# A change to a kernel

A Trainium2 kernel in Tile for eight cores. Each change is traced through the code before it is run; then its result is given, and at the end why.

## The inputs

From the reference program:

~~~python
kernel_name = 'mk_hybrid_d1_jaxref_r8_16f0fa'
~~~

The reference program's inputs, by name, type and shape, before any split over the cores:

~~~text
L0_attn_a_x: bfloat16 [8, 512, 128]
L0_attn_a_in_proj_w: bfloat16 [512, 128]
L0_attn_a_sel_proj_w: bfloat16 [2072, 128]
L0_attn_a_out_proj_w: bfloat16 [128, 512]
L0_attn_a_A_log: bfloat16 [8]
L0_attn_a_dt_bias: bfloat16 [8]
L0_attn_a_rms_weight: bfloat16 [512]
L0_attn_b_in_proj_w: bfloat16 [384, 128]
L0_attn_b_in_proj_b: bfloat16 [384]
L0_attn_b_out_proj_w: bfloat16 [128, 128]
L0_attn_b_out_proj_b: bfloat16 [128]
L0_ffn_weight: bfloat16 [128, 128]
L0_ffn_alpha: bfloat16 [1]
L0_ffn_bias: bfloat16 [128]
~~~

## The kernel

This version passes the check below.

~~~python
import math
import concourse.tile as tile
from concourse import mybir
F32 = mybir.dt.float32
BF16 = mybir.dt.bfloat16
AF = mybir.ActivationFunctionType
OP = mybir.AluOpType
AX = mybir.AxisListType
MM = OP.mult
NPE = 2
LAG = 3
def input_shard_spec() -> dict[str, tuple]:
    return {"L0_attn_a_x": (("core_a", "core_b", "hbm"), None, None)}
def kernel(tc: tile.TileContext, ins: dict, outs: list) -> None:
    nc = tc.nc
    V, S, G, T, Y = nc.vector, nc.scalar, nc.gpsimd, nc.tensor, nc.sync
    out = outs[0]
    x = ins["L0_attn_a_x"]
    win = ins["L0_attn_a_in_proj_w"]
    wsel = ins["L0_attn_a_sel_proj_w"]
    wout = ins["L0_attn_a_out_proj_w"]
    with (
        tc.sbuf_pool(name="sb", bufs=1) as sb,
        tc.sbuf_pool(name="wk", bufs=3) as wk,
        tc.psum_pool(name="pA", bufs=1) as pA,
        tc.psum_pool(name="pF", bufs=1) as pF,
        tc.psum_pool(name="pB", bufs=2) as pB,
        tc.psum_pool(name="pC", bufs=2) as pC,
        tc.psum_pool(name="pD", bufs=2) as pD,
    ):
        def ps(pool, shape, dtype=F32, name="p"):
            return pool.tile(shape, dtype, name=name, tag="p")
        S.preload_act_table_set("natural_log_exp_and_others")
        xa = sb.tile([128, 4, 128], BF16, name="xa")
        Y.dma_start(out=xa[:], in_=x[0].rearrange("(c p) d -> p c d", p=128))
        ws_n = sb.tile([24, 128], BF16, name="ws_n")
        Y.dma_start(out=ws_n[:], in_=wsel[2048:2072, :])
        dtb = sb.tile([128, 8], BF16, name="dtb")
        G.dma_start(out=dtb[:], in_=ins["L0_attn_a_dt_bias"][:].partition_broadcast(128))
        alog = sb.tile([128, 8], BF16, name="alog")
        G.dma_start(out=alog[:], in_=ins["L0_attn_a_A_log"][:].partition_broadcast(128))
        wu_n = sb.tile([128, 4, 128], BF16, name="wu_n")
        Y.dma_start(out=wu_n[:], in_=win.rearrange("(p b) d -> p b d", b=4))
        wc = sb.tile([128, 4, 2, 128], BF16, name="wc")
        wb = sb.tile([128, 4, 2, 128], BF16, name="wb")
        for hh in range(2):
            pr = slice(hh * 64, hh * 64 + 64)
            Y.dma_start(out=wc[pr], in_=wsel[1024:2048, :].rearrange("(g k i j) d -> k i g j d", k=2, i=64, j=2)[hh])
            Y.dma_start(out=wb[pr], in_=wsel[0:1024, :].rearrange("(g k i j) d -> k i g j d", k=2, i=64, j=2)[hh])
        wo_n = sb.tile([128, 4, 128], BF16, name="wo_n")
        Y.dma_start(out=wo_n[:], in_=wout.rearrange("o (b p) -> o b p", p=128))
        xr = sb.tile([128, 4, 128], BF16, name="xr")
        Y.dma_start(out=xr[:], in_=x[0].rearrange("(p c) d -> p c d", c=4))
        wf_n = sb.tile([128, 128], BF16, name="wf_n")
        Y.dma_start(out=wf_n[:], in_=ins["L0_ffn_weight"][:, :])
        rmsw = sb.tile([128, 512], BF16, name="rmsw")
        Y.dma_start(out=rmsw[:], in_=ins["L0_attn_a_rms_weight"][:].partition_broadcast(128))
        vecs = sb.tile([4, 128], BF16, name="vecs")
        Y.dma_start(out=vecs[0:3], in_=ins["L0_attn_b_in_proj_b"].rearrange("(a b) -> a b", b=128))
        Y.dma_start(out=vecs[3:4], in_=ins["L0_attn_b_out_proj_b"].rearrange("(a b) -> a b", b=128))
        alpha = sb.tile([128, 1], BF16, name="alpha")
        Y.dma_start(out=alpha[:], in_=ins["L0_ffn_alpha"][:].partition_broadcast(128))
        fbias = sb.tile([128, 128], BF16, name="fbias")
        Y.dma_start(out=fbias[:], in_=ins["L0_ffn_bias"][:].partition_broadcast(128))
        bo_b = sb.tile([128, 128], BF16, name="bo_b")
        Y.dma_start(out=bo_b[:], in_=ins["L0_attn_b_out_proj_b"][:].partition_broadcast(128))
        wqkv_n = sb.tile([128, 3, 128], BF16, name="wqkv_n")
        Y.dma_start(out=wqkv_n[:], in_=ins["L0_attn_b_in_proj_w"].rearrange("(b p) d -> p b d", b=3))
        wbo_n = sb.tile([128, 128], BF16, name="wbo_n")
        Y.dma_start(out=wbo_n[:], in_=ins["L0_attn_b_out_proj_w"][:, :])
        onesb = sb.tile([128, 128], BF16, name="onesb")
        V.memset(onesb[:], 1.0)
        eps5 = sb.tile([128, 1], F32, name="eps5")
        V.memset(eps5[:], 1e-5)
        eps6 = sb.tile([128, 1], F32, name="eps6")
        V.memset(eps6[:], 1e-6)
        toff = sb.tile([128, 2, 32], F32, name="toff")
        V.memset(toff[:, 0], 0.0)
        V.memset(toff[:, 1], 0.25)
        TTa = sb.tile([128, 4, 128], BF16, name="TTa")
        V.memset(TTa[:], 0.0)
        TTb = sb.tile([128, 4, 128], BF16, name="TTb")
        V.memset(TTb[:], 0.0)
        idb = sb.tile([128, 128], BF16, name="idb")
        G.affine_select(out=idb[:], in_=onesb[:], pattern=[[-1, 128]], compare_op=OP.is_equal,
                        fill=0.0, base=0, channel_multiplier=1)
        tri = sb.tile([128, 128], BF16, name="tri")
        G.affine_select(out=tri[:], in_=onesb[:], pattern=[[1, 128]], compare_op=OP.is_ge,
                        fill=0.0, base=0, channel_multiplier=-1)
        sh1 = sb.tile([128, 128], BF16, name="sh1")
        G.affine_select(out=sh1[:], in_=onesb[:], pattern=[[-1, 128]], compare_op=OP.is_equal,
                        fill=0.0, base=-1, channel_multiplier=1)
        sh2 = sb.tile([128, 128], BF16, name="sh2")
        G.affine_select(out=sh2[:], in_=onesb[:], pattern=[[-1, 128]], compare_op=OP.is_equal,
                        fill=0.0, base=127, channel_multiplier=128)
        um = sb.tile([128, 128], BF16, name="um")
        zerob = sb.tile([128, 128], BF16, name="zerob")
        V.memset(zerob[:], 0.0)
        G.affine_select(out=um[:], in_=zerob[:], pattern=[[1, 128]], compare_op=OP.is_ge,
                        fill=-30000.0, base=0, channel_multiplier=-1)
        blk0 = sb.tile([128, 16], BF16, name="blk0")
        G.affine_select(out=blk0[:], in_=onesb[:, 0:16], pattern=[[-8, 16]], compare_op=OP.is_ge,
                        fill=0.0, base=0, channel_multiplier=1)
        blk = sb.tile([128, 16], BF16, name="blk")
        G.affine_select(out=blk[:], in_=blk0[:], pattern=[[8, 16]], compare_op=OP.is_ge,
                        fill=0.0, base=7, channel_multiplier=-1)
        oht = sb.tile([128, 8], BF16, name="oht")
        V.tensor_tensor(out=oht[:], in0=idb[:, 0:8], in1=idb[:, 8:16], op=OP.add)
        ohd = sb.tile([128, 8], BF16, name="ohd")
        V.tensor_copy(ohd[:, 0:1], oht[:, 0:1])
        V.tensor_tensor(out=ohd[:, 1:8], in0=oht[:, 1:8], in1=oht[:, 0:7], op=OP.subtract)
        def ln_stats(src):
            st = wk.tile([128, 4, 6], F32, name="bnst")
            mv = wk.tile([128, 4, 2], F32, name="bnmv")
            for c in range(4):
                V.bn_stats(out=st[:, c], in_=src[:, c])
            for c in range(4):
                V.bn_aggr(out=mv[:, c], in_=st[:, c])
            lnv = wk.tile([128, 4], F32, name="lnv")
            S.activation(lnv[:], mv[:, :, 1], AF.Ln, bias=eps5[:])
            rs = wk.tile([128, 4], F32, name="rs")
            S.activation(rs[:], lnv[:], AF.Exp, scale=-0.5)
            return mv, rs
        def layernorm(src, dst):
            mv, rs = ln_stats(src)
            nm = wk.tile([128, 4], F32, name="nm")
            V.scalar_tensor_tensor(out=nm[:], in0=mv[:, :, 0], scalar=-1.0, in1=rs[:], op0=MM, op1=MM)
            for c in range(4):
                if c < 2:
                    V.tensor_scalar(out=dst[:, c], in0=src[:, c], scalar1=mv[:, c, 0:1],
                                    scalar2=rs[:, c:c + 1], op0=OP.subtract, op1=MM)
                else:
                    S.activation(dst[:, c], src[:, c], AF.Identity, bias=nm[:, c:c + 1], scale=rs[:, c:c + 1])
        def transpose4(src, pool):
            p = ps(pool, [128, 4, 128], BF16)
            for c in range(4):
                T.transpose(p[:, c], src[:, c], idb[:])
            return p
        def sm(name, shape=(128, 4, 8), dt=F32):
            return sb.tile(list(shape), dt, name=name)
        bc8 = lambda t: t[:].unsqueeze(1).to_broadcast([128, 4, 8])
        WT = {k: sb.tile([128, 8, 3, 64], BF16, name=f"WT{k}") for k in "cb"}
        def wevac(k, p, j, eng):
            o = WT[k][:, :, 1 + j].rearrange("d (g k) i -> d g k i", k=2)
            (S.copy if eng is S else V.tensor_copy)(o, p[:, :, j].rearrange("d g (k i) -> d g k i", k=2))
        def wtrans(k, src, eng):
            p = ps(pB, [128, 4, 2, 128], BF16)
            for g in range(4):
                for j in range(2):
                    T.transpose(p[:, g, j], src[:, g, j], idb[:])
            if eng is not None:
                for j in range(2):
                    wevac(k, p, j, eng)
            return p
        def wneg(k):
            V.tensor_scalar(out=WT[k][:, :, 0], in0=WT[k][:, :, 2], scalar1=-1.0, scalar2=None, op0=MM)
        u = sb.tile([128, 4, 512], BF16, name="u")
        wuT = sb.tile([128, 4, 128], BF16, name="wuT")
        def uproj(c, eng):
            p = ps(pC, [128, 512])
            T.matmul(p[:], zT[:, c], wuT[:].rearrange("d b (h r) -> d r b h", h=8), start=True, stop=True)
            (S.copy if eng is S else V.tensor_copy)(u[:, c], p[:])
        wos = sb.tile([128, 4, 128], BF16, name="wos")
        G.tensor_tensor(out=wos[:], in0=wo_n[:], in1=rmsw[:].rearrange("p (b q) -> p b q", b=4), op=MM)
        wbo_p = sb.tile([128, 8, 16], BF16, name="wbo_p")
        G.tensor_copy(wbo_p[:], wbo_n[:].rearrange("p (h d) -> p d h", d=8))
        onesf = sb.tile([128, 128], F32, name="onesf")
        G.memset(onesf[:], 1.0)
        aw = sb.tile([128, 128], F32, name="aw")
        asum = sb.tile([128, 1], F32, name="asum")
        tn = sb.tile([128, 2, 128], BF16, name="tn")
        tern = sb.tile([128, 128], F32, name="tern")
        ternc = sb.tile([128, 128], BF16, name="ternc")
        thr = sb.tile([128, 2], F32, name="thr")
        tm = sb.tile([128, 1], F32, name="tm")
        alphaf = sb.tile([128, 1], F32, name="alphaf")
        wall = sb.tile([128, 8, 128], BF16, name="wall")
        wboT = sb.tile([128, 2, 128], BF16, name="wboT")
        vecT = sb.tile([128, 4], F32, name="vecT")
        bvb = sb.tile([128, 1], BF16, name="bvb")
        bof = sb.tile([128, 128], F32, name="bof")
        woT = wall[:, 0:4]
        wtT = wall[:, 4]
        wqkvF = wall[:, 5:8].rearrange("d b p -> d (b p)")
        wvT = wall[:, 7].rearrange("p (h d) -> p d h", d=8)
        fb4 = lambda: fbias[:].unsqueeze(1).to_broadcast([128, 4, 128])
        def weights0():
            tc.keep_in_program_order(S.activation(aw[:], wf_n[:], AF.Abs, accum_out=asum[:]))
            p = ps(pD, [128, 1])
            T.matmul(p[:], onesf[:], asum[:], start=True, stop=True)
            V.tensor_scalar(out=thr[:, 0:1], in0=p[:], scalar1=1.0 / 16384.0, scalar2=0.7, op0=MM, op1=MM)
            V.tensor_scalar(out=thr[:, 1:2], in0=p[:], scalar1=-1.0 / 16384.0, scalar2=0.7, op0=MM, op1=MM)
            G.tensor_scalar(out=tn[:, 0], in0=wf_n[:], scalar1=thr[:, 0:1], scalar2=None, op0=OP.is_gt)
            G.tensor_scalar(out=tn[:, 1], in0=wf_n[:], scalar1=thr[:, 1:2], scalar2=None, op0=OP.is_lt)
            G.tensor_tensor(out=tern[:], in0=tn[:, 0], in1=tn[:, 1], op=OP.subtract)
        def weights():
            tc.keep_in_program_order(V.tensor_copy(alphaf[:], alpha[:]))
            V.tensor_reduce(out=tm[:], in_=tern[:], axis=AX.X, op=OP.add)
            V.tensor_scalar(out=tm[:], in0=tm[:], scalar1=1.0 / 128.0, scalar2=None, op0=MM)
            V.tensor_scalar(out=ternc[:], in0=tern[:], scalar1=tm[:], scalar2=alphaf[:], op0=OP.subtract, op1=MM)
            p = ps(pD, [128, 8, 128], BF16)
            for b in range(4):
                T.transpose(p[:, b], wos[:, b], idb[:])
            T.transpose(p[:, 4], ternc[:], idb[:])
            for b in range(3):
                T.transpose(p[:, 5 + b], wqkv_n[:, b], idb[:])
            V.tensor_copy(wall[:], p[:])
            p = ps(pD, [128, 4, 128], BF16)
            T.transpose(p[:, 0], wbo_n[:], idb[:])
            T.transpose(p[:, 1], wbo_p[:].rearrange("p d h -> p (d h)"), idb[:])
            T.transpose(p[:, 2, 0:4], vecs[:], idb[0:4, 0:4])
            V.tensor_copy(wboT[:], p[:, 0:2])
            V.tensor_copy(vecT[:], p[:, 2, 0:4])
            V.tensor_copy(bvb[:], p[:, 2, 2:3])
            p = ps(pD, [128, 128])
            T.matmul(p[:], bvb[:].to_broadcast([128, 128]), wboT[:, 0], start=True, stop=True)
            V.tensor_tensor(out=bof[:], in0=p[:], in1=bo_b[:], op=OP.add)
        def warm(n):
            p = ps(pF, [128, 4, 128])
            for _ in range(n):
                T.matmul(p[:], zerob[:], um[:].unsqueeze(1).to_broadcast([128, 4, 128]), start=True, stop=True)
        ET = mybir.EngineType
        region = tc.manual_schedule(engines={ET.PE, ET.DVE, ET.Activation})
        region.__enter__()
        wsT = sb.tile([128, 24], BF16, name="wsT")
        p = ps(pD, [128, 24], BF16)
        T.transpose(p[:], ws_n[:], idb[0:24, 0:24])
        S.copy(wsT[:], p[:])
        pE = ps(pA, [128, 4, 128], name="pE")
        pu = transpose4(wu_n, pC)
        T.matmul(pE[:], idb[:], um[:].unsqueeze(1).to_broadcast([128, 4, 128]), start=True, stop=False,
                 skip_group_check=True)
        z1 = sb.tile([128, 4, 128], BF16, name="z1")
        layernorm(xa, z1)
        zT = sb.tile([128, 4, 128], BF16, name="zT")
        p = ps(pD, [128, 4, 128], BF16)
        for c in (0, 2, 1, 3):
            T.transpose(p[:, c], z1[:, c], idb[:])
        V.tensor_copy(zT[:], p[:])
        S.copy(wuT[:], pu[:])
        aneg = sm("aneg", (128, 8))
        S.activation(aneg[:], alog[:], AF.Exp)
        psc = ps(pD, [128, 4, 24])
        for c in range(4):
            T.matmul(psc[:, c], zT[:, c], wsT[:], start=True, stop=True)
        ex = sm("ex", (128, 2, 4, 8))
        a0 = sm("a0")
        V.tensor_tensor(out=a0[:], in0=psc[:, :, 0:8], in1=bc8(dtb), op=OP.add)
        V.tensor_scalar(out=ex[:, 1], in0=psc[:, :, 8:16], scalar1=-1.0, scalar2=80.0, op0=MM, op1=OP.min)
        V.scalar_tensor_tensor(out=ex[:, 0], in0=a0[:], scalar=-1.0, in1=a0[:], op0=MM, op1=OP.min)
        ee = sm("ee", (128, 2, 4, 8))
        S.activation(ee[:], ex[:], AF.Exp)
        l1 = sm("l1")
        S.activation(l1[:], ee[:, 0], AF.Ln, bias=1.0)
        S.preload_act_table_set("trig_and_small")
        uproj(0, V)
        wtrans("c", wc, S)
        pwb = wtrans("b", wb, None)
        warm(1)
        lam = sm("lam")
        V.tensor_scalar(out=lam[:], in0=ee[:, 1], scalar1=1.0, scalar2=None, op0=OP.add)
        vv = sm("vv", (128, 3, 4, 8))
        vh = sm("vh", (128, 2, 3, 4, 8), BF16)
        V.scalar_tensor_tensor(out=vv[:, 0], in0=a0[:], scalar=0.0, in1=l1[:], op0=OP.max, op1=OP.add)
        V.tensor_tensor(out=vv[:, 1], in0=vv[:, 0], in1=psc[:, :, 16:24], op=MM)
        V.tensor_copy(vh[:, 0, 0:2], vv[:, 0:2])
        V.tensor_tensor(out=vh[:, 1, 0:2], in0=vv[:, 0:2], in1=vh[:, 0, 0:2], op=OP.subtract)
        V.reciprocal(out=lam[:], in_=lam[:])
        pcum = ps(pD, [128, 2, 4, 8])
        for k in range(2):
            T.matmul(pcum[:], tri[:], vh[:, k, 0:2], start=(k == 0), stop=False, skip_group_check=True)
            for j in range(1, 4):
                T.matmul(pcum[:, 1, j:4], onesb[:], vh[:, k, 1, 0:4 - j], start=False,
                         stop=(j == 3 and k == 1), skip_group_check=True)
        warm(3)
        MAGIC = 12582912.0
        ya = sm("ya", (128, 2, 32))
        V.scalar_tensor_tensor(out=ya[:], in0=pcum[:, 1].rearrange("p c h -> p (c h)").unsqueeze(1).to_broadcast([128, 2, 32]),
                               scalar=1.0 / (2.0 * math.pi), in1=toff[:], op0=MM, op1=OP.add)
        kk = sm("kk", (128, 2, 32))
        V.tensor_scalar(out=kk[:], in0=ya[:], scalar1=MAGIC, scalar2=MAGIC, op0=OP.add, op1=OP.subtract)
        V.tensor_tensor(out=ya[:], in0=ya[:], in1=kk[:], op=OP.subtract)
        S.activation(TTa[:, :, 0:16].rearrange("p c (k h) -> p k c h", k=2),
                     ya[:].rearrange("p k (c h) -> p k c h", c=4), AF.Sin, scale=6.283185)
        S.preload_act_table_set("natural_log_exp_and_others")
        cumA = sm("cumA")
        V.scalar_tensor_tensor(out=cumA[:], in0=pcum[:, 0], scalar=-1.0, in1=bc8(aneg), op0=MM, op1=MM)
        gam = sm("gam")
        V.tensor_tensor(out=gam[:], in0=lam[:], in1=vv[:, 0], op=MM)
        V.tensor_copy(TTb[:, :, 0:8], cumA[:])
        V.tensor_tensor(out=vv[:, 2], in0=vv[:, 0], in1=gam[:], op=OP.subtract)
        V.tensor_tensor(out=TTb[:, :, 8:16], in0=cumA[:], in1=TTb[:, :, 0:8], op=OP.subtract)
        V.tensor_copy(vh[:, 0, 2], vv[:, 2])
        wevac("b", pwb, 0, V)
        p = transpose4(TTa, pD)
        TRa = sb.tile([128, 4, 128], BF16, name="TRa")
        V.tensor_copy(TRa[:], p[:])
        V.tensor_tensor(out=vh[:, 1, 2], in0=vv[:, 2], in1=vh[:, 0, 2], op=OP.subtract)
        wneg("c")
        wevac("b", pwb, 1, V)
        wneg("b")
        tdr = nc.dram_tensor("trig_rows", [16, 512], BF16)
        Y.dma_start(out=tdr[:, :], in_=TRa[0:16].rearrange("p c t -> p (c t)"))
        trig = sb.tile([128, 8, 2, 512], BF16, name="trig")
        for h in range(NPE, 8):
            Y.dma_start(out=trig[:, h], in_=tdr[:, :].rearrange("(k h) t -> h k t", k=2)[h].partition_broadcast(128))
        p = transpose4(TTb, pD)
        TRb = sb.tile([128, 4, 128], BF16, name="TRb")
        S.copy(TRb[:], p[:])
        bcasts = {}
        def trigb(h, k):
            p = ps(pC, [128, 4, 128])
            T.matmul(p[:], idb[:, k * 8 + h:k * 8 + h + 1].to_broadcast([128, 128]), TRa[:],
                     start=True, stop=True)
            bcasts[h, k] = p
        trigb(0, 1)
        trigb(0, 0)
        ptot = ps(pD, [128, 2, 4, 8])
        for k in range(2):
            T.matmul(ptot[:, 0], onesb[:], vh[:, k, 0], start=(k == 0), stop=False, skip_group_check=True)
        for k in range(2):
            T.matmul(ptot[:, 1], sh1[:], vh[:, k, 2], start=False, stop=False, skip_group_check=True)
            T.matmul(ptot[:, 1, 0:3], sh2[:], vh[:, k, 2, 1:4], start=False, stop=(k == 1), skip_group_check=True)
        warm(2)
        zz0 = wk.tile([128, 2, 4, 128], BF16, name="zz")
        V.tensor_tensor(out=zz0[:, 1], in0=zT[:], in1=bcasts[0, 1][:], op=MM)
        ww = sm("ww")
        V.tensor_tensor(out=ww[:], in0=gam[:], in1=ptot[:, 1], op=OP.add)
        dec = sm("dec", (128, 3, 4, 8))
        V.scalar_tensor_tensor(out=dec[:, 2], in0=ptot[:, 0], scalar=-1.0, in1=bc8(aneg), op0=MM, op1=MM)
        V.tensor_scalar(out=ww[:], in0=ww[:], scalar1=1e-18, scalar2=None, op0=OP.max)
        lw = sm("lw")
        S.activation(lw[:], ww[:], AF.Ln)
        V.tensor_tensor(out=zz0[:, 0], in0=zT[:], in1=bcasts[0, 0][:], op=MM)
        nd = sm("nd")
        bs = sm("bs")
        V.tensor_tensor(out=bs[:], in0=lw[:], in1=cumA[:], op=OP.subtract)
        V.tensor_tensor(out=nd[:], in0=gam[:], in1=ww[:], op=OP.subtract)
        V.tensor_copy(dec[:, 1], cumA[:])
        V.tensor_tensor(out=dec[:, 0], in0=dec[:, 2], in1=bs[:], op=OP.add)
        edec = sm("edec", (128, 3, 4, 8))
        S.activation(edec[:], dec[:], AF.Exp)
        etot = sm("etot", dt=BF16)
        wq = sm("wq", (128, 2, 4, 8), BF16)
        V.tensor_tensor(out=wq[:], in0=TTa[:, :, 0:16].rearrange("p c (k h) -> p k c h", k=2),
                        in1=edec[:, 0].unsqueeze(1).to_broadcast([128, 2, 4, 8]), op=MM)
        V.tensor_copy(etot[:], edec[:, 2])
        region.__exit__(None, None, None)
        uq = sb.tile([128, 2, 3, 512], BF16, name="uq")
        Q = sb.tile([128, 3, 2, 512], BF16, name="Q")
        h8 = lambda ap: ap.rearrange("p (q h) -> p q h", h=8)
        def qstate(c):
            for k in range(2):
                V.tensor_tensor(out=h8(uq[:, k, c]), in0=h8(u[:, c]),
                                in1=wq[:, k, c].unsqueeze(1).to_broadcast([128, 64, 8]), op=MM)
                p = ps(pC, [128, 512])
                T.matmul(p[:], z1[:, c], uq[:, k, c], start=True, stop=True)
                if c == 0:
                    S.copy(Q[:, c, k], p[:])
                else:
                    tmp = wk.tile([128, 512], BF16, name="qtmp")
                    V.tensor_tensor(out=h8(tmp[:]), in0=h8(Q[:, c - 1, k]),
                                    in1=etot[:, c].unsqueeze(1).to_broadcast([128, 64, 8]), op=MM)
                    V.tensor_tensor(out=Q[:, c, k], in0=p[:], in1=tmp[:], op=OP.add)
        yd = sb.tile([128, 4, 8, 64], BF16, name="yd")
        yo = sb.tile([128, 3, 8, 64], BF16, name="yo")
        yT = sb.tile([128, 4, 512], BF16, name="yT")
        yq = sb.tile([128, 4, 512], BF16, name="yq")
        PRs = {}
        def decay(h):
            pe = pE
            T.matmul(pe[:], ohd[:, h:h + 1].to_broadcast([128, 128]), TRb[:], start=False, stop=True,
                     skip_group_check=True)
            E = wk.tile([128, 4, 128], BF16, name="E")
            for c in range(4):
                S.activation(E[:, c], pe[:, c], AF.Exp, bias=bs[:, c, h:h + 1])
            DG = wk.tile([128, 4, 128], BF16, name="DG")
            G.affine_select(out=DG[:], in_=nd[:, :, h:h + 1].to_broadcast([128, 4, 128]),
                            pattern=[[0, 4], [-1, 128]], compare_op=OP.is_equal,
                            fill=0.0, base=0, channel_multiplier=1)
            G.tensor_tensor(out=E[:], in0=E[:], in1=DG[:], op=OP.add)
            return E
        def rotate(h):
            zz = zz0 if h == 0 else wk.tile([128, 2, 4, 128], BF16, name="zz")
            for k in range(2):
                if h == 0:
                    continue
                if h < NPE:
                    trigb(h, k)
                    V.tensor_tensor(out=zz[:, k], in0=zT[:], in1=bcasts[h, k][:], op=MM)
                else:
                    V.tensor_tensor(out=zz[:, k], in0=zT[:], in1=trig[:, h, k].rearrange("p (c t) -> p c t", c=4), op=MM)
            CB = sb.tile([128, 2, 4, 128], BF16, name=f"CB{h}")
            for m, w in enumerate("cb"):
                p = ps(pB, [128, 4, 128])
                wt = WT[w][:, h].rearrange("d a b -> d (a b)")
                T.matmul(p[:], wt[:, 64:192], zz[:, 1], start=True, stop=False)
                T.matmul(p[:], wt[:, 0:128], zz[:, 0], start=False, stop=True)
                S.copy(CB[:, m], p[:])
            PRs[h] = CB
            return zz, CB
        def inner(h, zz, CB, E):
            pg = ps(pC, [128, 4, 128])
            for c in range(4):
                T.matmul(pg[:, c], CB[:, 1, c], CB[:, 0, c], start=True, stop=True)
            M = wk.tile([128, 4, 128], BF16, name="M")
            V.tensor_tensor(out=M[:], in0=pg[:], in1=E[:], op=MM)
            py = ps(pF, [128, 4, 64])
            for c in range(4):
                T.matmul(py[:, c], M[:, c], h8(u[:, c])[:, :, h], start=True, stop=True)
            S.copy(yd[:, :, h], py[:])
        hn = sb.tile([128, 4, 2, 3, 64], BF16, name="hn")
        def states(b):
            p = ps(pD, [128, 2, 3, 64])
            for e in range(2):
                h = 2 * b + e
                wt = WT["b"][:, h].rearrange("d a b -> d (a b)")
                for k in range(2):
                    T.matmul(p[:, e], wt[:, 64 * k:64 * k + 128],
                             Q[:, :, k].rearrange("p c (q h) -> p c q h", h=8)[:, :, :, h], start=(k == 0), stop=(k == 1))
            (S.copy if b % 2 else V.tensor_copy)(hn[:, b], p[:])
        def off(b):
            py = ps(pD, [128, 3, 2, 64])
            for e in range(2):
                for c in range(3):
                    T.matmul(py[:, c, e], PRs[2 * b + e][:, 0, c + 1], hn[:, b, e, c], start=True, stop=True)
            V.tensor_tensor(out=yo[:, :, 2 * b:2 * b + 2], in0=py[:],
                            in1=edec[:, 1, 1:4, 2 * b:2 * b + 2].unsqueeze(3).to_broadcast([128, 3, 2, 64]), op=MM)
        def ytrans(b):
            p = ps(pD, [128, 4, 128])
            for c in range(4):
                T.matmul(p[:, c], yd[:, c, 2 * b:2 * b + 2].rearrange("p h q -> p (h q)"), idb[:],
                         start=True, stop=(c == 0), skip_group_check=True)
                if c:
                    T.matmul(p[:, c], yo[:, c - 1, 2 * b:2 * b + 2].rearrange("p h q -> p (h q)"), idb[:],
                             start=False, stop=True, skip_group_check=True)
            V.tensor_copy(yT[:, b].rearrange("p (c t) -> p c t", c=4), p[:])
            if b == 3:
                S.activation(yq[:, b].rearrange("p (c t) -> p c t", c=4), p[:], AF.Square)
            else:
                G.tensor_tensor(out=yq[:, b], in0=yT[:, b], in1=yT[:, b], op=MM)
        for h in range(8):
            E = decay(h)
            if h == 6:
                off(2)
                ytrans(2)
            zz, PR = rotate(h)
            if h == 0:
                warm(4)
                for c in range(1, 4):
                    uproj(c, S if c == 2 else V)
            if h == 7:
                off(3)
            inner(h, zz, PR, E)
            if h == 0:
                weights0()
            if 0 < h < 4:
                qstate(h - 1)
            if h == 2:
                weights()
            if h == 3:
                for b in range(4):
                    states(b)
            if h == 4:
                off(0)
                ytrans(0)
            if h == 5:
                off(1)
                ytrans(1)
        ytrans(3)
        pss = ps(pC, [128, 4])
        pa = ps(pB, [128, 4, 128])
        for b in range(4):
            for c in range(4):
                lw_ = yT[:, b].rearrange("p (t c) -> p c t", c=4)[:, c]
                lq_ = yq[:, b].rearrange("p (t c) -> p c t", c=4)[:, c]
                T.matmul(pa[:, c], lw_, woT[:, b], start=(b == 0 and c == 0), stop=(b == 3 and c == 3), skip_group_check=True)
                T.matmul(pss[:, c:c + 1], lq_, onesb[:, 0:1], start=(b == 0 and c == 0), stop=(b == 3 and c == 3), skip_group_check=True)
        l2 = sb.tile([128, 4], F32, name="l2")
        S.activation(l2[:], pss[:], AF.Ln, bias=eps6[:], scale=1.0 / 512.0)
        r2 = sb.tile([128, 4], F32, name="r2")
        S.activation(r2[:], l2[:], AF.Exp, scale=-0.5)
        x1 = sb.tile([128, 4, 128], BF16, name="x1")
        for c in range(4):
            V.scalar_tensor_tensor(out=x1[:, c], in0=pa[:, c], scalar=r2[:, c:c + 1], in1=xr[:, c],
                                   op0=MM, op1=OP.add)
        def ffn(src, dst):
            sbias = wk.tile([128, 4, 128], F32, name="sbias")
            G.tensor_tensor(out=sbias[:], in0=src[:], in1=fb4(), op=OP.add)
            p = transpose4(src, pD)
            zt = wk.tile([128, 4, 128], BF16, name="ztf")
            for k in range(2):
                S.copy(zt[:, 2 * k:2 * k + 2], p[:, 2 * k:2 * k + 2])
            mv, rs = ln_stats(src)
            p = ps(pB, [128, 4, 128])
            for c in range(4):
                T.matmul(p[:, c], zt[:, c], wtT, start=True, stop=True)
            for c in range(4):
                V.scalar_tensor_tensor(out=dst[:, c], in0=p[:, c], scalar=rs[:, c:c + 1], in1=sbias[:, c],
                                       op0=MM, op1=OP.add)
        x2 = sb.tile([128, 4, 128], BF16, name="x2")
        ffn(x1, x2)
        x2r = sb.tile([128, 512], BF16, name="x2r")
        grp = [list(range(8))]
        with tc.collective(replica_groups=grp, shared_outs=[x2r[:]], sems=1) as cc:
            (recv,) = cc.sems
            inc = cc.remote_dma_broadcast_einops(
                x2r[:], x2[:].rearrange("p c d -> p (c d)"), remote_sem=recv,
                rearrange="R (S i) f -> S (R i) f")
            cc.wait_inc(recv, inc, acquire=[x2r[:]])
        x2v = x2r[:].rearrange("p (c d) -> p c d", c=4)
        z3 = sb.tile([128, 4, 128], BF16, name="z3")
        layernorm(x2v, z3)
        x2b = sb.tile([128, 4, 128], F32, name="x2b")
        G.tensor_tensor(out=x2b[:], in0=x2v, in1=bof[:].unsqueeze(1).to_broadcast([128, 4, 128]), op=OP.add)
        p = transpose4(z3, pD)
        z3D = sb.tile([128, 8, 2, 64], BF16, name="z3D")
        V.tensor_copy(z3D[:, :, 0].rearrange("p s (c i) -> p c s i", c=4), p[:].rearrange("p c (s i) -> p c s i", s=8))
        S.copy(z3D[:, :, 1].rearrange("p s (c i) -> p c s i", c=4), p[:].rearrange("p c (s i) -> p c s i", s=8))
        qT = sb.tile([128, 4, 128], BF16, name="qT")
        kT = sb.tile([128, 8, 64], BF16, name="kT")
        p = ps(pA, [128, 512])
        T.matmul(p[:], wqkvF[:, 0:128], z3D[:, :, 0], start=True, stop=True)
        S.activation(qT[:].rearrange("p a b -> p (a b)"), p[:], AF.Identity, bias=vecT[:, 0:1])
        p = ps(pF, [128, 512])
        T.matmul(p[:], wqkvF[:, 128:256], z3D[:, :, 0], start=True, stop=True)
        V.tensor_scalar(out=kT[:].rearrange("p a b -> p (a b)"), in0=p[:], scalar1=vecT[:, 1:2], scalar2=None, op0=OP.add)
        v = sb.tile([128, 8, 128], BF16, name="v")
        for half in range(2):
            p = ps(pB, [128, 4, 128])
            for q in range(4):
                s = half * 4 + q
                T.matmul(p[:, q], z3D[:, s].rearrange("p a b -> p (a b)"),
                         wvT, start=True, stop=True)
            S.copy(v[:, half * 4:half * 4 + 4], p[:])
        psS = ps(pC, [128, 4, 8, 16])
        for j in range(4):
            pr = wk.tile([128, 8, 2, 64], BF16, name="pr", bufs=4)
            V.tensor_tensor(out=pr[:], in0=qT[:, j].rearrange("p (a b) -> p a b", a=2).unsqueeze(1).to_broadcast([128, 8, 2, 64]),
                            in1=kT[:].unsqueeze(2).to_broadcast([128, 8, 2, 64]), op=MM)
            for s in range(8):
                T.matmul(psS[:, j, s], pr[:, s].rearrange("p a b -> p (a b)"), blk[:], start=True, stop=True)
        mx = sb.tile([128, 4, 16], F32, name="mx")
        V.tensor_reduce(out=mx[:], in_=psS[:].rearrange("p j s h -> p j h s"), axis=AX.X, op=OP.max)
        sd = sb.tile([128, 4, 8, 16], F32, name="sd")
        V.tensor_tensor(out=sd[:], in0=psS[:], in1=mx[:].unsqueeze(2).to_broadcast([128, 4, 8, 16]), op=OP.subtract)
        es = sb.tile([128, 4, 8, 16], BF16, name="es")
        S.activation(es[:], sd[:], AF.Exp, scale=1.0 / math.sqrt(8.0))
        psum = ps(pB, [128, 4, 16])
        for s in range(8):
            T.matmul(psum[:], idb[:], es[:, :, s], start=(s == 0), stop=(s == 7))
        rsum = sb.tile([128, 4, 16], F32, name="rsum")
        V.reciprocal(out=rsum[:], in_=psum[:])
        rsb = sb.tile([128, 4, 16], BF16, name="rsb")
        V.tensor_copy(rsb[:], rsum[:])
        pb = sb.tile([128, 4, 8, 16], BF16, name="pb")
        V.tensor_tensor(out=pb[:], in0=es[:], in1=rsb[:].unsqueeze(2).to_broadcast([128, 4, 8, 16]), op=MM)
        pT = ps(pD, [128, 4, 128])
        for j in range(4):
            pv = wk.tile([128, 8, 8, 16], BF16, name="pv", bufs=4)
            V.tensor_tensor(out=pv[:], in0=v[:].rearrange("p s (d h) -> p s d h", d=8),
                            in1=pb[:, j].unsqueeze(2).to_broadcast([128, 8, 8, 16]), op=MM)
            for s in range(8):
                T.matmul(pT[:, j], pv[:, s].rearrange("p d h -> p (d h)"), idb[:], start=(s == 0), stop=(s == 7))
        aT = sb.tile([128, 4, 8, 16], BF16, name="aT")
        S.copy(aT[:].rearrange("p c s i -> p s c i"), pT[:].rearrange("p j (s c i) -> p (j s) c i", s=2, c=4))
        p = ps(pA, [128, 4, 128])
        for c in range(4):
            T.matmul(p[:, c], aT[:, c].rearrange("p s i -> p (s i)"), wboT[:, 1], start=True, stop=True)
        x3 = sb.tile([128, 4, 128], BF16, name="x3")
        V.tensor_tensor(out=x3[:], in0=p[:], in1=x2b[:], op=OP.add)
        x4 = sb.tile([128, 4, 128], BF16, name="x4")
        ffn(x3, x4)
        every = sb.tile([128, 8, 512], BF16, name="every")
        with tc.collective(replica_groups=grp, shared_outs=[every[:]], sems=1) as cc:
            (recv,) = cc.sems
            inc = cc.remote_dma_broadcast_einops(
                every[:], x4[:].rearrange("p c d -> p (c d)"), remote_sem=recv, repeat="R p f -> S p R f")
            cc.wait_inc(recv, inc, acquire=[every[:]])
        for s in range(8):
            eng = (Y, S)[s % 2]
            eng.dma_start(out=out[s].rearrange("(r i c) d -> i r (c d)", r=8, i=16),
                          in_=every[s * 16:(s + 1) * 16])
~~~

## The check

Each version is built for the chip and then run in the instruction-level simulator with its race detector on. The run must end, and the outputs must be finite and agree with the reference within bounds. A version can fail by a data race, a semaphore race, a deadlock, NaN or inf, wrong values, a read of memory that it has not written, or a refusal by the build. The simulator fills memory that was never written with NaN and refuses most reads of bytes that still belong to an earlier tile. Tile gives a tile its slot at its first write; tiles of one tag take their slots in the order in which the code first writes them, while other ready work may be reordered; a deadlock over slots is found when the kernel is built.

## Change 1, to the kernel above

~~~diff
--- before.py
+++ after.py
@@ -35,6 +35,8 @@
         Y.dma_start(out=xa[:], in_=x[0].rearrange("(c p) d -> p c d", p=128))
         ws_n = sb.tile([24, 128], BF16, name="ws_n")
         Y.dma_start(out=ws_n[:], in_=wsel[2048:2072, :])
+        wf_n = sb.tile([128, 128], BF16, name="wf_n")
+        Y.dma_start(out=wf_n[:], in_=ins["L0_ffn_weight"][:, :])
         dtb = sb.tile([128, 8], BF16, name="dtb")
         G.dma_start(out=dtb[:], in_=ins["L0_attn_a_dt_bias"][:].partition_broadcast(128))
         alog = sb.tile([128, 8], BF16, name="alog")
@@ -51,8 +53,6 @@
         Y.dma_start(out=wo_n[:], in_=wout.rearrange("o (b p) -> o b p", p=128))
         xr = sb.tile([128, 4, 128], BF16, name="xr")
         Y.dma_start(out=xr[:], in_=x[0].rearrange("(p c) d -> p c d", c=4))
-        wf_n = sb.tile([128, 128], BF16, name="wf_n")
-        Y.dma_start(out=wf_n[:], in_=ins["L0_ffn_weight"][:, :])
         rmsw = sb.tile([128, 512], BF16, name="rmsw")
         Y.dma_start(out=rmsw[:], in_=ins["L0_attn_a_rms_weight"][:].partition_broadcast(128))
         vecs = sb.tile([4, 128], BF16, name="vecs")
@@ -161,9 +161,7 @@
             T.matmul(p[:], zT[:, c], wuT[:].rearrange("d b (h r) -> d r b h", h=8), start=True, stop=True)
             (S.copy if eng is S else V.tensor_copy)(u[:, c], p[:])
         wos = sb.tile([128, 4, 128], BF16, name="wos")
-        G.tensor_tensor(out=wos[:], in0=wo_n[:], in1=rmsw[:].rearrange("p (b q) -> p b q", b=4), op=MM)
         wbo_p = sb.tile([128, 8, 16], BF16, name="wbo_p")
-        G.tensor_copy(wbo_p[:], wbo_n[:].rearrange("p (h d) -> p d h", d=8))
         onesf = sb.tile([128, 128], F32, name="onesf")
         G.memset(onesf[:], 1.0)
         aw = sb.tile([128, 128], F32, name="aw")
@@ -184,20 +182,12 @@
         wqkvF = wall[:, 5:8].rearrange("d b p -> d (b p)")
         wvT = wall[:, 7].rearrange("p (h d) -> p d h", d=8)
         fb4 = lambda: fbias[:].unsqueeze(1).to_broadcast([128, 4, 128])
-        def weights0():
-            tc.keep_in_program_order(S.activation(aw[:], wf_n[:], AF.Abs, accum_out=asum[:]))
-            p = ps(pD, [128, 1])
-            T.matmul(p[:], onesf[:], asum[:], start=True, stop=True)
-            V.tensor_scalar(out=thr[:, 0:1], in0=p[:], scalar1=1.0 / 16384.0, scalar2=0.7, op0=MM, op1=MM)
-            V.tensor_scalar(out=thr[:, 1:2], in0=p[:], scalar1=-1.0 / 16384.0, scalar2=0.7, op0=MM, op1=MM)
-            G.tensor_scalar(out=tn[:, 0], in0=wf_n[:], scalar1=thr[:, 0:1], scalar2=None, op0=OP.is_gt)
-            G.tensor_scalar(out=tn[:, 1], in0=wf_n[:], scalar1=thr[:, 1:2], scalar2=None, op0=OP.is_lt)
-            G.tensor_tensor(out=tern[:], in0=tn[:, 0], in1=tn[:, 1], op=OP.subtract)
-        def weights():
-            tc.keep_in_program_order(V.tensor_copy(alphaf[:], alpha[:]))
+        def weights_a():
             V.tensor_reduce(out=tm[:], in_=tern[:], axis=AX.X, op=OP.add)
+            V.tensor_copy(alphaf[:], alpha[:])
             V.tensor_scalar(out=tm[:], in0=tm[:], scalar1=1.0 / 128.0, scalar2=None, op0=MM)
             V.tensor_scalar(out=ternc[:], in0=tern[:], scalar1=tm[:], scalar2=alphaf[:], op0=OP.subtract, op1=MM)
+        def weights_b():
             p = ps(pD, [128, 8, 128], BF16)
             for b in range(4):
                 T.transpose(p[:, b], wos[:, b], idb[:])
@@ -205,6 +195,7 @@
             for b in range(3):
                 T.transpose(p[:, 5 + b], wqkv_n[:, b], idb[:])
             V.tensor_copy(wall[:], p[:])
+        def weights_c():
             p = ps(pD, [128, 4, 128], BF16)
             T.transpose(p[:, 0], wbo_n[:], idb[:])
             T.transpose(p[:, 1], wbo_p[:].rearrange("p d h -> p (d h)"), idb[:])
@@ -212,6 +203,7 @@
             V.tensor_copy(wboT[:], p[:, 0:2])
             V.tensor_copy(vecT[:], p[:, 2, 0:4])
             V.tensor_copy(bvb[:], p[:, 2, 2:3])
+        def weights_d():
             p = ps(pD, [128, 128])
             T.matmul(p[:], bvb[:].to_broadcast([128, 128]), wboT[:, 0], start=True, stop=True)
             V.tensor_tensor(out=bof[:], in0=p[:], in1=bo_b[:], op=OP.add)
@@ -220,7 +212,7 @@
             for _ in range(n):
                 T.matmul(p[:], zerob[:], um[:].unsqueeze(1).to_broadcast([128, 4, 128]), start=True, stop=True)
         ET = mybir.EngineType
-        region = tc.manual_schedule(engines={ET.PE, ET.DVE, ET.Activation})
+        region = tc.manual_schedule(engines={ET.PE, ET.DVE, ET.Activation, ET.Pool})
         region.__enter__()
         wsT = sb.tile([128, 24], BF16, name="wsT")
         p = ps(pD, [128, 24], BF16)
@@ -240,6 +232,7 @@
         S.copy(wuT[:], pu[:])
         aneg = sm("aneg", (128, 8))
         S.activation(aneg[:], alog[:], AF.Exp)
+        S.activation(aw[:], wf_n[:], AF.Abs, accum_out=asum[:])
         psc = ps(pD, [128, 4, 24])
         for c in range(4):
             T.matmul(psc[:, c], zT[:, c], wsT[:], start=True, stop=True)
@@ -253,6 +246,15 @@
         l1 = sm("l1")
         S.activation(l1[:], ee[:, 0], AF.Ln, bias=1.0)
         S.preload_act_table_set("trig_and_small")
+        pth = ps(pF, [128, 1])
+        T.matmul(pth[:], onesf[:], asum[:], start=True, stop=True)
+        V.tensor_scalar(out=thr[:, 0:1], in0=pth[:], scalar1=1.0 / 16384.0, scalar2=0.7, op0=MM, op1=MM)
+        V.tensor_scalar(out=thr[:, 1:2], in0=pth[:], scalar1=-1.0 / 16384.0, scalar2=0.7, op0=MM, op1=MM)
+        G.tensor_scalar(out=tn[:, 0], in0=wf_n[:], scalar1=thr[:, 0:1], scalar2=None, op0=OP.is_gt)
+        G.tensor_scalar(out=tn[:, 1], in0=wf_n[:], scalar1=thr[:, 1:2], scalar2=None, op0=OP.is_lt)
+        G.tensor_tensor(out=tern[:], in0=tn[:, 0], in1=tn[:, 1], op=OP.subtract)
+        G.tensor_tensor(out=wos[:], in0=wo_n[:], in1=rmsw[:].rearrange("p (b q) -> p b q", b=4), op=MM)
+        G.tensor_copy(wbo_p[:], wbo_n[:].rearrange("p (h d) -> p d h", d=8))
         uproj(0, V)
         wtrans("c", wc, S)
         pwb = wtrans("b", wb, None)
@@ -345,69 +347,73 @@
         V.tensor_tensor(out=wq[:], in0=TTa[:, :, 0:16].rearrange("p c (k h) -> p k c h", k=2),
                         in1=edec[:, 0].unsqueeze(1).to_broadcast([128, 2, 4, 8]), op=MM)
         V.tensor_copy(etot[:], edec[:, 2])
-        region.__exit__(None, None, None)
         uq = sb.tile([128, 2, 3, 512], BF16, name="uq")
         Q = sb.tile([128, 3, 2, 512], BF16, name="Q")
         h8 = lambda ap: ap.rearrange("p (q h) -> p q h", h=8)
-        def qstate(c):
-            for k in range(2):
-                V.tensor_tensor(out=h8(uq[:, k, c]), in0=h8(u[:, c]),
-                                in1=wq[:, k, c].unsqueeze(1).to_broadcast([128, 64, 8]), op=MM)
-                p = ps(pC, [128, 512])
-                T.matmul(p[:], z1[:, c], uq[:, k, c], start=True, stop=True)
-                if c == 0:
-                    S.copy(Q[:, c, k], p[:])
-                else:
-                    tmp = wk.tile([128, 512], BF16, name="qtmp")
-                    V.tensor_tensor(out=h8(tmp[:]), in0=h8(Q[:, c - 1, k]),
-                                    in1=etot[:, c].unsqueeze(1).to_broadcast([128, 64, 8]), op=MM)
-                    V.tensor_tensor(out=Q[:, c, k], in0=p[:], in1=tmp[:], op=OP.add)
+        pQ = {}
+        def qin(c, k, eng):
+            eng.tensor_tensor(out=h8(uq[:, k, c]), in0=h8(u[:, c]),
+                              in1=wq[:, k, c].unsqueeze(1).to_broadcast([128, 64, 8]), op=MM)
+        def qmm(c, k):
+            pQ[k] = ps(pD, [128, 512])
+            T.matmul(pQ[k][:], z1[:, c], uq[:, k, c], start=True, stop=True)
+        def qout(c, k):
+            if c == 0:
+                S.copy(Q[:, c, k], pQ[k][:])
+                return
+            tmp = wk.tile([128, 512], BF16, name="qtmp")
+            V.tensor_tensor(out=h8(tmp[:]), in0=h8(Q[:, c - 1, k]),
+                            in1=etot[:, c].unsqueeze(1).to_broadcast([128, 64, 8]), op=MM)
+            V.tensor_tensor(out=Q[:, c, k], in0=pQ[k][:], in1=tmp[:], op=OP.add)
         yd = sb.tile([128, 4, 8, 64], BF16, name="yd")
         yo = sb.tile([128, 3, 8, 64], BF16, name="yo")
         yT = sb.tile([128, 4, 512], BF16, name="yT")
         yq = sb.tile([128, 4, 512], BF16, name="yq")
-        PRs = {}
-        def decay(h):
-            pe = pE
-            T.matmul(pe[:], ohd[:, h:h + 1].to_broadcast([128, 128]), TRb[:], start=False, stop=True,
+        Es, zzs, CBs, pgs, Ms, pys, pcb = {}, {0: zz0}, {}, {}, {}, {}, {}
+        def e_mm(h):
+            T.matmul(pE[:], ohd[:, h:h + 1].to_broadcast([128, 128]), TRb[:], start=False, stop=True,
                      skip_group_check=True)
-            E = wk.tile([128, 4, 128], BF16, name="E")
-            for c in range(4):
-                S.activation(E[:, c], pe[:, c], AF.Exp, bias=bs[:, c, h:h + 1])
-            DG = wk.tile([128, 4, 128], BF16, name="DG")
+            Es[h] = wk.tile([128, 4, 128], BF16, name="E")
+        def e_exp(h, cs):
+            for c in cs:
+                S.activation(Es[h][:, c], pE[:, c], AF.Exp, bias=bs[:, c, h:h + 1])
+        def dg(h):
+            DG = wk.tile([128, 4, 128], BF16, name="DG", bufs=4)
             G.affine_select(out=DG[:], in_=nd[:, :, h:h + 1].to_broadcast([128, 4, 128]),
                             pattern=[[0, 4], [-1, 128]], compare_op=OP.is_equal,
                             fill=0.0, base=0, channel_multiplier=1)
-            G.tensor_tensor(out=E[:], in0=E[:], in1=DG[:], op=OP.add)
-            return E
-        def rotate(h):
-            zz = zz0 if h == 0 else wk.tile([128, 2, 4, 128], BF16, name="zz")
-            for k in range(2):
-                if h == 0:
-                    continue
+            DGs[h] = DG
+        DGs = {}
+        def e_fix(h):
+            G.tensor_tensor(out=Es[h][:], in0=Es[h][:], in1=DGs[h][:], op=OP.add)
+        def rot(h):
+            zz = wk.tile([128, 2, 4, 128], BF16, name="zz")
+            for k in (1, 0):
                 if h < NPE:
                     trigb(h, k)
                     V.tensor_tensor(out=zz[:, k], in0=zT[:], in1=bcasts[h, k][:], op=MM)
                 else:
                     V.tensor_tensor(out=zz[:, k], in0=zT[:], in1=trig[:, h, k].rearrange("p (c t) -> p c t", c=4), op=MM)
-            CB = sb.tile([128, 2, 4, 128], BF16, name=f"CB{h}")
-            for m, w in enumerate("cb"):
-                p = ps(pB, [128, 4, 128])
-                wt = WT[w][:, h].rearrange("d a b -> d (a b)")
-                T.matmul(p[:], wt[:, 64:192], zz[:, 1], start=True, stop=False)
-                T.matmul(p[:], wt[:, 0:128], zz[:, 0], start=False, stop=True)
-                S.copy(CB[:, m], p[:])
-            PRs[h] = CB
-            return zz, CB
-        def inner(h, zz, CB, E):
+            zzs[h] = zz
+        def cb_mm(h, m):
+            if m == 0:
+                CBs[h] = sb.tile([128, 2, 4, 128], BF16, name=f"CB{h}")
+            p = pcb[h, m] = ps(pB, [128, 4, 128])
+            wt = WT["cb"[m]][:, h].rearrange("d a b -> d (a b)")
+            T.matmul(p[:], wt[:, 64:192], zzs[h][:, 1], start=True, stop=False)
+            T.matmul(p[:], wt[:, 0:128], zzs[h][:, 0], start=False, stop=True)
+        def cb_out(h, m):
+            S.copy(CBs[h][:, m], pcb[h, m][:])
+        def gram(h):
             pg = ps(pC, [128, 4, 128])
             for c in range(4):
-                T.matmul(pg[:, c], CB[:, 1, c], CB[:, 0, c], start=True, stop=True)
-            M = wk.tile([128, 4, 128], BF16, name="M")
-            V.tensor_tensor(out=M[:], in0=pg[:], in1=E[:], op=MM)
+                T.matmul(pg[:, c], CBs[h][:, 1, c], CBs[h][:, 0, c], start=True, stop=True)
+            Ms[h] = wk.tile([128, 4, 128], BF16, name="M")
+            V.tensor_tensor(out=Ms[h][:], in0=pg[:], in1=Es[h][:], op=MM)
+        def diag(h):
             py = ps(pF, [128, 4, 64])
             for c in range(4):
-                T.matmul(py[:, c], M[:, c], h8(u[:, c])[:, :, h], start=True, stop=True)
+                T.matmul(py[:, c], Ms[h][:, c], h8(u[:, c])[:, :, h], start=True, stop=True)
             S.copy(yd[:, :, h], py[:])
         hn = sb.tile([128, 4, 2, 3, 64], BF16, name="hn")
         def states(b):
@@ -418,12 +424,12 @@
                 for k in range(2):
                     T.matmul(p[:, e], wt[:, 64 * k:64 * k + 128],
                              Q[:, :, k].rearrange("p c (q h) -> p c q h", h=8)[:, :, :, h], start=(k == 0), stop=(k == 1))
-            (S.copy if b % 2 else V.tensor_copy)(hn[:, b], p[:])
+            S.copy(hn[:, b], p[:])
         def off(b):
             py = ps(pD, [128, 3, 2, 64])
             for e in range(2):
                 for c in range(3):
-                    T.matmul(py[:, c, e], PRs[2 * b + e][:, 0, c + 1], hn[:, b, e, c], start=True, stop=True)
+                    T.matmul(py[:, c, e], CBs[2 * b + e][:, 0, c + 1], hn[:, b, e, c], start=True, stop=True)
             V.tensor_tensor(out=yo[:, :, 2 * b:2 * b + 2], in0=py[:],
                             in1=edec[:, 1, 1:4, 2 * b:2 * b + 2].unsqueeze(3).to_broadcast([128, 3, 2, 64]), op=MM)
         def ytrans(b):
@@ -439,43 +445,101 @@
                 S.activation(yq[:, b].rearrange("p (c t) -> p c t", c=4), p[:], AF.Square)
             else:
                 G.tensor_tensor(out=yq[:, b], in0=yT[:, b], in1=yT[:, b], op=MM)
-        for h in range(8):
-            E = decay(h)
-            if h == 6:
+        pp = {}
+        def outproj(b):
+            if b == 0:
+                pp["s"] = ps(pB, [128, 4])
+                pp["a"] = ps(pB, [128, 4, 128])
+            for c in range(4):
+                lw_ = yT[:, b].rearrange("p (t c) -> p c t", c=4)[:, c]
+                T.matmul(pp["a"][:, c], lw_, woT[:, b], start=(b == 0 and c == 0), stop=(b == 3 and c == 3), skip_group_check=True)
+            for c in range(4):
+                lq_ = yq[:, b].rearrange("p (t c) -> p c t", c=4)[:, c]
+                T.matmul(pp["s"][:, c:c + 1], lq_, onesb[:, 0:1], start=(b == 0 and c == 0), stop=(b == 3 and c == 3), skip_group_check=True)
+        dg(0)
+        dg(1)
+        e_mm(0)
+        for i in range(10):
+            if 1 <= i <= 8:
+                e_fix(i - 1)
+            if i + 2 < 8:
+                dg(i + 2)
+            if i == 1:
+                qin(2, 0, G)
+            if i == 2:
+                qin(2, 1, G)
+            if i < 8:
+                e_exp(i, (0, 1))
+                cb_mm(i, 0)
+                cb_out(i, 0)
+                cb_mm(i, 1)
+                e_exp(i, (2, 3))
+                cb_out(i, 1)
+            if i == 0:
+                uproj(1, V)
+                uproj(2, S)
+                uproj(3, V)
+            if i + 1 < 8:
+                rot(i + 1)
+            if i == 0:
+                qin(0, 0, V)
+                qin(0, 1, V)
+                warm(3)
+            if i == 1:
+                qin(1, 0, V)
+                qin(1, 1, V)
+            if i == 7:
                 off(2)
+                ytrans(1)
+            if 1 <= i <= 8:
+                gram(i - 1)
+            if i == 1:
+                qmm(0, 0)
+                qmm(0, 1)
+                weights_a()
+            if i == 2:
+                weights_c()
+                qmm(1, 0)
+                qmm(1, 1)
+            if i == 3:
+                qout(1, 0)
+                qout(1, 1)
+                qmm(2, 0)
+                qmm(2, 1)
+            if i == 4:
+                qout(2, 0)
+                qout(2, 1)
+                weights_b()
+            if i == 5:
+                states(0)
+                states(1)
+                weights_d()
+            if i == 6:
+                off(0)
+                off(1)
+                states(2)
+            if i == 6:
+                ytrans(0)
+                states(3)
+            if i == 7:
                 ytrans(2)
-            zz, PR = rotate(h)
-            if h == 0:
-                warm(4)
-                for c in range(1, 4):
-                    uproj(c, S if c == 2 else V)
-            if h == 7:
+            if i == 8:
                 off(3)
-            inner(h, zz, PR, E)
-            if h == 0:
-                weights0()
-            if 0 < h < 4:
-                qstate(h - 1)
-            if h == 2:
-                weights()
-            if h == 3:
-                for b in range(4):
-                    states(b)
-            if h == 4:
-                off(0)
-                ytrans(0)
-            if h == 5:
-                off(1)
-                ytrans(1)
-        ytrans(3)
-        pss = ps(pC, [128, 4])
-        pa = ps(pB, [128, 4, 128])
-        for b in range(4):
-            for c in range(4):
-                lw_ = yT[:, b].rearrange("p (t c) -> p c t", c=4)[:, c]
-                lq_ = yq[:, b].rearrange("p (t c) -> p c t", c=4)[:, c]
-                T.matmul(pa[:, c], lw_, woT[:, b], start=(b == 0 and c == 0), stop=(b == 3 and c == 3), skip_group_check=True)
-                T.matmul(pss[:, c:c + 1], lq_, onesb[:, 0:1], start=(b == 0 and c == 0), stop=(b == 3 and c == 3), skip_group_check=True)
+                outproj(0)
+                outproj(1)
+            if 1 <= i <= 8:
+                diag(i - 1)
+            if i == 1:
+                qout(0, 0)
+                qout(0, 1)
+            if i + 1 < 8:
+                e_mm(i + 1)
+            if i == 8:
+                ytrans(3)
+                outproj(2)
+                outproj(3)
+        region.__exit__(None, None, None)
+        pss, pa = pp["s"], pp["a"]
         l2 = sb.tile([128, 4], F32, name="l2")
         S.activation(l2[:], pss[:], AF.Ln, bias=eps6[:], scale=1.0 / 512.0)
         r2 = sb.tile([128, 4], F32, name="r2")
~~~

### Trace

1. Hunks, in the diff's order.
- The `wf_n` load moves up the SP queue.
- `wos` and `wbo_p` keep their tiles, but their Pool writes move into the region.
- `weights0` is dissolved. `weights` is split into `weights_a` (no PSUM), `weights_b`, `weights_c` and `weights_d` (tag of `pD`).
- `manual_schedule` gains `ET.Pool`.
- The Abs activation on `aw`/`asum` moves after `aneg`.
- The threshold chain moves after the table preload, with `pth` in `pF`, followed by the Pool ops and the `wos`/`wbo_p` writes.
- `region.__exit__` moves past the whole head loop.
- `qstate` becomes `qin`/`qmm`/`qout`, and PSUM moves from `pC` to `pD`.
- `decay`, `rotate` and `inner` become `e_mm`, `e_exp`, `dg`, `e_fix`, `rot`, `cb_mm`, `cb_out`, `gram` and `diag`. `DG` gets `bufs=4`.
- `states` copies on ScalarE only. `off` reads `CBs`.
- `outproj` places its two sums in `pB`; `pss` was in `pC`.
- The loop runs ten trips, software-pipelined.

2. Governing question. With four engines held in code order, a deadlock needs an instruction that waits for one later in code. Data dependencies always point backward in code. Here only a slot wait can point forward, when a tile is first written while an access to its slot's previous tile still lies ahead in the code. Each tag is therefore walked.

3. `pF`, one slot. `pth` is written by one matmul and read by the two `thr` ops, which come before `warm(1)` in code. Then come `warm(1)`, `warm(3)`, `warm(2)`, `warm(3)` at i=0, and `py` in each `diag`. `S.copy(yd[:, :, h], py[:])` stands directly behind its matmuls. No later reader crosses a new tile.

4. `pB`, two slots. `wtrans("c")` and `pwb` fill both. `wevac("b", pwb, 1, V)` is well before `cb_mm(0, 0)`. In trip i the order is `cb_mm(i,0)`, `cb_out(i,0)`, `cb_mm(i,1)`, `cb_out(i,1)`, so both are free after i=7. At i=8 `pp["a"]` and `pp["s"]` take both slots; no `pB` tile follows until `ffn`, which comes after `l2` has read `pss` and `x1` has read `pa`. The tile() calls name "s" first while the writes start with "a"; slots go by first write, so nothing is crossed.

5. `pC`, two slots. `pu` is read by `S.copy(wuT...)` before `uproj(0, V)`. `trigb(0,1)` and `trigb(0,0)` are both consumed by the `zz0` multiplies before i=0. Then `uproj(1..3)`, each evacuated at once, the two `trigb` calls of `rot(1)`, and one `pg` per `gram`, read in the same function. This tag clears.

6. `pD`, two slots, carries most of the change.
- i=1: `qmm(0,0)` and `qmm(0,1)` hold both slots. `weights_a` takes none, and `diag` uses `pF`. `qout(0,0)` and `qout(0,1)` read both at the end of the trip.
- i=2: `weights_c` takes one and its three DVE copies follow. `qmm(1,0)` takes the other; `qmm(1,1)` waits for the `weights_c` copies, which are earlier in code.
- i=3: nothing on `pD` precedes `qout(1,0)` and `qout(1,1)`. Then `qmm(2,*)` takes both.
- i=4: `qout(2,*)`, then `weights_b`, evacuated to `wall`.
- i=5: `states(0)`, `states(1)`, `weights_d`, each self-contained.
- i=6: `off(0)`, `off(1)`, `states(2)`, `ytrans(0)`, `states(3)`.
- i=7: `off(2)`, `ytrans(1)`, `ytrans(2)`.
- i=8: `off(3)`, then `ytrans(3)`.
`pQ` is keyed by k only; each `qout(c)` precedes `qmm(c+1)`, so the key never names the wrong tile. Before the loop, `ptot` is last read by `dec[:, 2]` and `ww`. No forward wait appears.

7. SBUF rings. `E` has three slots: `Es[h]` is first written by `e_exp(h, (0, 1))` in trip h and last read by `gram(h)` in trip h+1, so two are live. `DG` has four: when `dg(i+2)` writes, tiles i and i+1 are live, and i-1 was just consumed by `e_fix(i - 1)`. `zz` has three: `zzs[i+1]` is written in trip i after `cb_mm(i,*)`. `M` lives within one trip. The extra `DG` slot costs 1 KiB per partition; growth is small.

8. Does any moved read come before its writer?
- `tern` is written on Pool before the loop; `weights_a` reads it at i=1. `ternc` and `wos` precede `weights_b` at i=4. `wbo_p` precedes `weights_c`; `bvb` and `wboT` precede `weights_d`.
- `onesf` is memset before the region, and `asum` by the Abs before `pth`.
- `qin(2,0,G)` at i=1 reads `u[:, 2]`, written by `uproj(2, S)` at i=0. `qin(0,*)` at i=0 reads `u[:, 0]`, and `qin(1,*)` reads `u[:, 1]`.
- `qmm(2,k)` at i=3 follows `qin(2,1,G)` at i=2.
- `states(0)` at i=5 needs all of `Q`; `qout(2,1)` is at i=4.
- `DGs = {}` is bound before the first `dg(0)` call.

9. Heads into outputs. `ytrans(1)` at i=7 needs `yd` heads 2 and 3 (`diag` in trips 3 and 4) and `off(1)` at i=6. `ytrans(2)` at i=7 needs heads 4 and 5 (trips 5 and 6) and `off(2)` earlier in that trip. `off(3)` at i=8 needs `CBs[7]`, made at i=7, and `hn` from `states(3)`. `ytrans(3)` stands after `diag(7)` at i=8. Trip 9 meets no condition.

10. `pE` accumulation: could `e_mm(i+1)` change the bank before head i is fully read? `e_exp(i, (0, 1))` and `e_exp(i, (2, 3))` both precede it in trip i, and Tile tracks that write-after-read. The `ohd` columns still go 0 to 7 in order, so the differences telescope to row h.

11. The output projection's flags. The Trainium skill's PSUM page says `first_mm` clears the written bits of the whole bank. `start=(b == 0 and c == 0)` is the first write in each of two separate banks, and later columns find clear bits and overwrite. Splitting the c loops keeps that order; other matmuls between the batches go to other banks.

12. Engine legality. The Trainium skill says GpSimd cannot access PSUM; the Pool operands `u`, `wq`, `uq`, `Es`, `DGs` and `thr` are SBUF. Abs runs with the exp/ln set active, and cheap functions such as abs are filler in that set.

13. Cycle through Pool and SP: the Pool `wos` write waits for `wo_n` and `rmsw`, plain loads with no producer. The trig loads depend on `TRa`, made by DVE, PE and ScalarE. `e_fix(0)` waits only on earlier work.

14. Weighing. No slot wait points forward, no read precedes its writer, and the arithmetic is the same sums rearranged. The riskiest new access is the pair of `qmm` tiles holding both `pD` slots across trips; `qout(1, 0)` and `qout(1, 1)` ahead of `qmm(2, 0)` close it. What remains is how the builder treats Pool in the region, which the printed lines do not show. The forecast is a pass.

Verdict before the run: it passes the check (chance of passing: 86 in 100).

### Result

The version passed the check.

## Why change 1 passed

A near version deadlocked:

~~~text
concourse.bass_interp.DeadlockException: Deadlock detected!
Tile p_568 (needed by I-569, InstMatmult from kernel.py::410) is waiting for a slot of tag 'p' (without tag= or offset=, a tile's tag is its name) of pool 'pC' (bufs=2); all of that tag's slots are held by p_530, p_532.
If the tiles on a line above must be live at the same time, raise bufs= for their tag or give some of them another tag.
Core 0, ins I-570, InstMatmult from kernel.py::410 deadlocked waiting for instruction I-569, InstMatmult from kernel.py::410 to start in instruction I-570
[cut]
~~~

From that version to this one:

~~~diff
--- before.py
+++ after.py
@@ -356,5 +356,5 @@
                               in1=wq[:, k, c].unsqueeze(1).to_broadcast([128, 64, 8]), op=MM)
         def qmm(c, k):
-            pQ[k] = ps(pC, [128, 512])
+            pQ[k] = ps(pD, [128, 512])
             T.matmul(pQ[k][:], z1[:, c], uq[:, k, c], start=True, stop=True)
         def qout(c, k):
@@ -499,7 +499,7 @@
                 weights_a()
             if i == 2:
+                weights_c()
                 qmm(1, 0)
                 qmm(1, 1)
-                weights_c()
             if i == 3:
                 qout(1, 0)
~~~

The riskiest spot is the life of the `qmm` tiles: `qmm(1, 0)` and `qmm(1, 1)` are written at i=2 and read only by `qout` at i=3, so they occupy two slots across a trip boundary. At i=3 `gram(2)` comes before `qout(1, 0)` and takes a `pC` tile. The near version put `pQ` in `pC` as well. Its message says p_568, needed by a matmul, waits for a `pC` slot, with both slots held by p_530 and p_532. Counting on from the first hunk, which begins at line 356, line 410 is the matmul in `gram`. The first `pC` tiles left to be read in a later trip are the two `qmm(1, *)` tiles, so they are the holders and the `gram(2)` tile is the one that waits.

DVE keeps code order in the region: the multiply in `gram(2)` into `Ms[h]` stands before the `qout(1, *)` adds that would free the slots, and it needs the blocked matmul. That closes the cycle.

`pQ[k] = ps(pD, [128, 512])` breaks it, because no `pD` tile is first written between `qmm(1, 1)` and `qout(1, 1)`. Moving `weights_c()` ahead of `qmm(1, 0)` keeps that true: left behind them, it would ask for a `pD` slot at i=2 with both held, and its DVE copies would precede `qout` (not run). The i=3 pair is read by `qout(2, *)` before `weights_b()`.

The deciding rule, a slot wait that only later code can satisfy, comes from the code order and the message.

The trace in hindsight. The forecast was right. Step 6 decided it: it walked `pD` trip by trip, found both slots held from i=2 to `qout(1, *)` at i=3, and noted that `weights_c` is evacuated earlier in code. Step 5 walked `pC` and found every tile read soon after its writing, which is exactly what the near version lacked. Step 14 left open how the builder treats Pool in the region; the pass settles that for the build and the simulator, and nothing about the chip.

To carry over. When a pipelined loop inside a manually scheduled region leaves PSUM tiles to be read in a later trip, list every first write of the same tag between their writing and their reading: if it needs a held slot and its consumer precedes the releasing reader on an in-order engine, the build deadlocks.
